# A change to a kernel

A Trainium2 kernel in raw Bass. Each change is traced through the code before it is run; then its result is given, and at the end why.

## The inputs

From the reference program:

~~~python
kernel_name = 'mk_adaln_attn_ffn_d1_seqx_r4_9fc849'
~~~

The reference program's inputs, by name, type and shape:

~~~text
x: float32 [8, 512, 256]
itok_B_0_7: int32 [8]
L0_cond_weight: float32 [8, 256, 256]
L0_cond_bias: float32 [8, 256]
L0_attn_W_Q: float32 [256, 256]
L0_attn_W_K: float32 [256, 256]
L0_attn_W_V: float32 [256, 256]
L0_attn_W_o: float32 [256, 256]
L0_cond2_wi: float32 [1024, 256]
L0_cond2_wo: float32 [256, 1024]
L0_cond2_common_wi_a: float32 [16, 256]
L0_cond2_common_wi_b: float32 [1024, 16]
L0_cond2_common_wo_a: float32 [16, 1024]
L0_cond2_common_wo_b: float32 [256, 16]
L0_cond2_experts_wi_a: float32 [8, 16, 256]
L0_cond2_experts_wi_b: float32 [8, 1024, 16]
L0_cond2_experts_wo_a: float32 [8, 16, 1024]
L0_cond2_experts_wo_b: float32 [8, 256, 16]
L0_ffn_w1: float32 [8, 256, 512]
L0_ffn_b1: float32 [8, 512]
L0_ffn_w2: float32 [8, 512, 512]
L0_ffn_b2: float32 [8, 512]
L0_ffn_w3: float32 [8, 512, 256]
L0_ffn_b3: float32 [8, 256]
L0_ffn_gate_w: float32 [256, 8]
L0_ffn_gate_b: float32 [8]
~~~

## The kernel

This version passes the check below. Parts that the changes do not touch are left out, as marked.

~~~python
from contextlib import ExitStack
import concourse.bass as bass
from concourse import mybir
F32 = mybir.dt.float32
F32R = mybir.dt.float32r
BF16 = mybir.dt.bfloat16
I32 = mybir.dt.int32
U32 = mybir.dt.uint32
ALU = mybir.AluOpType
ACT = mybir.ActivationFunctionType
AX = mybir.AxisListType
P = 128
B, S, D = 8, 512, 256
KD = D // P
TB = S // P
HEADS, DH = 16, 16
STRIP = 64
HC = HEADS * STRIP // P
PART = 32
F = 1024
KF = F // P
R = 16
RANK = 2 * R
COPIES = 4
LORA_LOADS, LORA_HIGHS, LORA_LOWS = 4, 6, 4
BASE_PIECES = 8
NE = 8
H = 512
KH = H // P
NT = B * TB
ROW = D + NE
AHEAD = 4
HIT_GROUP = NT // 4
TILES = (2 * B * S + NE * (P - 1)) // P
assert TILES % 2
TW = TILES + TILES % 2
ROUTE_REST = 3900
BIG = 1.0e30
W1_AT, W2_AT, W3_AT = 0, KD * H, KD * H + KH * H
W_ALL = W3_AT + KH * D
W_PIECE = 512
W_PIECES = W_ALL // W_PIECE
W_SLOTS = 3
RUN_AT = 2 * NT + NE
PV_BANK = 6
PAIRS = HEADS // 2
QUADS = PAIRS // 2
SCORE_CHUNKS = ((3,), (2, 0), (1,))
KEY_CHUNKS = ((0,), (3, 1), (2,))
CHUNKS = len(SCORE_CHUNKS)
PT_AT = {0: 0, 3: S, 1: S + P, 2: 2 * S}
PT_COLS = 2 * S + 2 * P
M_ROW = 32
MM_COLS = P + 2 * TB
M_LAG, ST_LAG, PV_LAG, NORM_LAG = 4, 5, 12, 20
STEPS = NORM_LAG + 2 + 6 * (QUADS - 2)
def chunk_at(n):
    return divmod(n, CHUNKS) if 0 <= n < PAIRS * CHUNKS else None
def every(n, period, count):
    return n // period if n % period == 0 and 0 <= n < period * count else None
def work_at(step):
    return (chunk_at(step), chunk_at(step - ST_LAG), every(step - M_LAG, CHUNKS, PAIRS),
            every(step - PV_LAG, 2 * CHUNKS, QUADS), every(step - NORM_LAG, 4 * CHUNKS, KD))
PT_SLOTS = 6
BEHIND = 8
HID_EARLY = 4
H_PIECES = 4
LOW_PIECES = 4
FILLERS = ([(("hid", j), k) for j in range(HID_EARLY, KF) for k in range(KD)] +
# ... lines 70 to 73 left out
FILL_COUNTS = [2] * 5 + [1] * 7 + [0] + [1] * 5 + [0, 1, 0, 1, 1, 1, 0] + [2] * 5 + [0, 1, 0, 1]
LORA_STEPS = {29: (0, 1), 30: (1, 2), 31: (2, 3), 32: (3, 4), 33: (4, 6)}
LOW_STEPS = {30: (0, 1), 32: (1, 2), 33: (2, 4)}
CAST_LAG = 9
def fillers_at(step, feeds, leads):
    first = sum(FILL_COUNTS[:step])
    return [(name, piece) for name, piece in FILLERS[first:first + FILL_COUNTS[step]]
            if (leads if name[0] == "next" else feeds)]
def opening(attends, feeds):
    quads = [[(w, 4 * c + pair) for pair in range(4)] for c in range(KD) for w in ("qs", "ks")]
    order = [] if feeds else [("cond", o) for o in range(KD)]
    order += [("q", 0), ("k", 0), ("x1t", 0), ("x1t", 1), ("q", 1), ("k", 1), ("v", 0)]
    order += quads[0] + [("low_i", 0)] + quads[1] + [("hid", 0), ("v", 1)] + quads[2] + [("hid", 1)] + quads[3]
    order += [("hid", j) for j in range(2, HID_EARLY)]
    ours = ("cond", "q", "k", "v", "qs", "ks")
    return [n for n in order if (attends if n[0] in ours else feeds)]
# ... lines 90 to 97 left out
    def take(name, kind):
        bank = rings[kind][turn[kind] % len(rings[kind])]
        turn[kind] += 1
        plan[name] = (bank, uses[bank])
        uses[bank] += 1
# ... lines 103 to 106 left out
        for half in range(2) if score is not None else ():
            take(("s", *score, half), "score")
        for half in range(2) if late is not None else ():
# ... lines 110 to 126 left out
    def __init__(self, b):
        first, end, last = (isinstance(b, int) and b == i for i in (0, B - 1, B))
        self.n = b
        self.b = None if last else b
        self.p = None if first else b - 1
        self.leads = not end and not last
        self.plan = (Round.first_plan if first else Round.end_plan if end else Round.last_plan if last
                     else Round.full_plan)
        self.opening = opening(not last, not first)
    def fillers(self, step):
        return fillers_at(step, self.p is not None, self.leads)
    def start(self, i, more=0):
        if isinstance(self.n, int) and self.n == 0:
            return more
        if isinstance(self.n, int) and self.n == B:
            return Round.total(i) - Round.last_uses[i] + more
        return self.n * Round.full_uses[i] + (Round.first_uses[i] - Round.full_uses[i] + more)
    @staticmethod
    def total(i):
        return Round.first_uses[i] + (B - 2) * Round.full_uses[i] + Round.end_uses[i] + Round.last_uses[i]
def build_kernel(nc, xT, x_cond_w, x_cond_b, itok, wq, wk, wv, wo, wi_t, wo_t, lora_at, lora_wb, lora_ao, lora_bo,
                 gate_w, gate_b, w_all, b1, b2, b3, ident, maskd, tri, sel, marks, swap, iota_r, iota_t,
                 tok, thr, out):
    hrows = nc.dram_tensor("hrows", [B * S, ROW], F32, kind="Internal").ap()
    wsplit = nc.dram_tensor("wsplit", [NE, P, 2, W_ALL], F32, kind="Internal").ap()
    out_rows = out.rearrange("b s d -> (b s) d")
    outer = ExitStack()
    part_a = ExitStack()
    with outer:
        def sb(name, shape, dt, ctx=outer):
            return ctx.enter_context(nc.sbuf_tensor(name, shape, dt))
        def sem(name):
            return outer.enter_context(nc.semaphore(name))
        bank = [outer.enter_context(nc.psum_tensor(f"bank{i}", [P, 512], F32)) for i in range(8)]
        id_f = sb("id_f", [P, P], F32)
        id_b = sb("id_b", [P, P], BF16)
        mask_b = sb("mask_b", [P, P], BF16)
        itok_sb = sb("itok_sb", [1, B], I32)
        gb_sb = sb("gb_sb", [P, NE], F32)
        logits = sb("logits", [P, NT, NE], F32)
        attn = ExitStack()
        with attn:
            q_sb = sb("q_sb", [P, HC, S], F32R, attn)
            k_sb = sb("k_sb", [P, HC, S], F32R, attn)
            v_sb = sb("v_sb", [P, TB, KD, 4, 3, DH], F32, attn)
            probs_t = sb("probs_t", [P, PT_SLOTS, PT_COLS], F32, attn)
            x_in = sb("x_in", [P, KD, S], F32, attn)
            cond_high = sb("cond_high", [P, KD, S], F32R, attn)
            cond_low = sb("cond_low", [P, KD, S], F32R, attn)
        with ExitStack() as weights:
            wst = sb("wst", [P, W_SLOTS, 2, W_ALL], F32R, weights)
        attn_space = sb("attn_space", [P, 2, 2, W_ALL], F32)
        behind_attn = sb("behind_attn", [P, BEHIND, S], F32)
        marks_sb = sb("marks_sb", [P, 3], F32, part_a)
        mm_sb = sb("mm_sb", [P, MM_COLS], F32R, part_a)
        id_r = sb("id_r", [P, P], F32R, part_a)
        swap_sb = sb("swap_sb", [P, P], F32, part_a)
        x1t = sb("x1t", [P, KD, S], F32, part_a)
        wc_sb = sb("wc_sb", [P, KD, D], F32, part_a)
        bc_sb = sb("bc_sb", [P, KD], F32, part_a)
        with ExitStack() as shared:
            wq_raw = sb("wq_raw", [P, KD, D], F32, shared)
        wq_low = sb("wq_low", [P, KD, D], F32R, part_a)
        wq_high = sb("wq_high", [P, KD, D], F32R, part_a)
# ... lines 191 to 200 left out
        nmax = sb("nmax", [P, 2, 2, TB], F32, part_a)
# ... lines 202 to 225 left out
        bo = sb("bo", [COPIES * RANK, D], F32R, part_a)
        with ExitStack() as shared:
            low_i = sb("low_i", [COPIES * RANK, S], F32R, shared)
        low_o = sb("low_o", [COPIES * RANK, S], F32R, part_a)
        with ExitStack() as shared:
            parts = sb("parts", [P, KD, 4, S], F32R, shared)
        hid_high = sb("hid_high", [P, KF, S], F32R, part_a)
        with ExitStack() as shared:
            sel_f = sb("sel_f", [P, 4, P], F32, shared)
        with ExitStack() as shared:
            wb_top = sb("wb_top", [COPIES * RANK, F], F32R, shared)
        hid_low = sb("hid_low", [P, KF, S], F32R, part_a)
        with ExitStack() as shared:
            mask_f = sb("mask_f", [P, P], F32, shared)
        with ExitStack() as shared:
            bo_top = sb("bo_top", [COPIES * RANK, D], F32R, shared)
            ao_raw = sb("ao_raw", [P, KF, RANK], F32, shared)
        x1_sb = sb("x1_sb", [P, TB, D], F32, part_a)
        h_sb = sb("h_sb", [P, TB, ROW], F32, part_a)
        gw_sb = sb("gw_sb", [P, KD, NE], F32, part_a)
        glog = sb("glog", [P, TB, NE], F32, part_a)
        gmax = sb("gmax", [P, TB], F32, part_a)
        gexp = sb("gexp", [P, TB, NE], F32, part_a)
# ... lines 249 to 322 left out
        full = [sem(f"bank{i}_filled") for i in range(8)]
        free = [sem(f"bank{i}_drained") for i in range(8)]
        s_itok = sem("s_itok")
        s_const = sem("s_const")
# ... lines 327 to 336 left out
        s_hid_high = sem("s_hid_high")
        s_in = sem("s_in")
        s_xres = sem("s_xres")
        s_lora = sem("s_lora")
        s_x1out = sem("s_x1out")
        s_hout = sem("s_hout")
        s_prep = sem("s_prep")
        s_prep_high = sem("s_prep_high")
        s_cond_high = sem("s_cond_high")
        s_idb = sem("s_idb")
        s_hi = sem("s_hi")
        s_mhigh = sem("s_mhigh")
        s_msplit = sem("s_msplit")
        s_pmask = sem("s_pmask")
        s_ot = sem("s_ot")
        s_vzero = sem("s_vzero")
        s_gneg = sem("s_gneg")
        s_gexp = sem("s_gexp")
        s_gchain = sem("s_gchain")
# ... lines 356 to 385 left out
        s_tick = sem("s_tick")
        s_add = sem("s_add")
        N_CONST, N_MID, N_RC = 5, 5, 5
        BX, BT1, BT2, BL1, BL2, BL3 = 0, 1, 2, 3, 4, 5
        block = outer.enter_context(nc.Block())
        def filled(eng, name, rd):
            i, k = rd.plan[name]
            eng.wait_ge(full[i], rd.start(i, k + 1))
        def drained(eng, name, rd):
            i, k = rd.plan[name]
            eng.wait_ge(free[i], rd.start(i, k + 2))
        def vacant(eng, name, rd, after=()):
            least = {rd.plan[name][0]: rd.plan[name][1] + 1}
            for other in after:
                i, k = rd.plan[other]
                least[i] = max(least.get(i, 0), k + 2)
            for i, v in least.items():
                eng.wait_ge(free[i], rd.start(i, v))
        def at(name, rd):
            return bank[rd.plan[name][0]]
        def done(ins, name, rd):
            ins.then_inc(full[rd.plan[name][0]], 1)
        def taken(ins, name, rd):
            ins.then_inc(free[rd.plan[name][0]], 1)
        def base_piece(n):
            if n < BASE_PIECES // 2:
                cols = slice(n % 2 * 512, (n % 2 + 1) * 512)
                return wi_high[:, n // 2, cols], wi_low[:, n // 2, cols], wi_raw[:, n // 2, cols]
            rows = slice(2 * (n - BASE_PIECES // 2), 2 * (n - BASE_PIECES // 2) + 2)
            return tuple(w[:, rows, :].rearrange("p j d -> p (j d)") for w in (wf_high, wf_low, wf_raw))
        def query_tiles(u):
            at_col = 0
            for i in SCORE_CHUNKS[u]:
                yield i, slice(at_col, at_col + (i + 1) * P)
                at_col += (i + 1) * P
        def key_tiles(u):
            at_col = 0
            for kb in KEY_CHUNKS[u]:
                yield kb, slice(at_col, at_col + S - kb * P)
                at_col += S - kb * P
        key_tiles_width = [sum(S - kb * P for kb in chunk) for chunk in KEY_CHUNKS]
        def m_parts(part):
            return (mm_sb[:, 0:P].rearrange("p (h c) -> p h c", h=2)[:, :, M_ROW:M_ROW + 2 * TB]
                    .rearrange("p h (i s) -> p h i s", s=2)[:, :, :, part])
        before_b = [Round.total(i) for i in range(8)]
        PRE_BANK, ID_BANK = 0, 1
        LEAD_BANKS = (3, 7)
# ... lines 433 to 439 left out
            def expert_of(b):
                return sp.value_load(itok_sb[0:1, bass.ds(b, 1)], min_val=0, max_val=NE - 1)
            def load_in(b, e):
                sp.dma_start(x_in[:, :, :], xT[bass.ds(b, 1), :, :, :].rearrange("o p k t -> (o p) k t")
                             ).then_inc(s_in, 16)
                sp.dma_start(wc_sb[:, :, :], x_cond_w[bass.ds(e, 1), :, :, :].rearrange("o p k t -> (o p) k t")
                             ).then_inc(s_in, 16)
                sp.dma_start(bc_sb[:, :], x_cond_b[bass.ds(e, 1), :, :].rearrange("o p k -> (o p) k")
                             ).then_inc(s_in, 16)
            def load_lora(e):
                sp.dma_start(at_raw[:, :, :], lora_at[bass.ds(e, 1), :, :, :].rearrange("o p k r -> (o p) k r")
                             ).then_inc(s_lora, 16)
                sp.dma_start(wb_raw[:, :], lora_wb[bass.ds(e, 1), :, :].rearrange("o r n -> (o r) n")
                             ).then_inc(s_lora, 16)
                sp.dma_start(ao_raw[:, :, :], lora_ao[bass.ds(e, 1), :, :, :].rearrange("o p k r -> (o p) k r")
                             ).then_inc(s_lora, 16)
                sp.dma_start(bo_raw[:, :], lora_bo[bass.ds(e, 1), :, :].rearrange("o r n -> (o r) n")
                             ).then_inc(s_lora, 16)
            def load_res(b):
                sp.dma_start(x1t[:, :, :], xT[bass.ds(b, 1), :, :, :].rearrange("o p k t -> (o p) k t")
                             ).then_inc(s_xres, 16)
            def value(rd, name, more):
                i, k = rd.plan[name]
                v = rd.start(i, k + more)
                return v if isinstance(v, int) else sp.snap(v)
            def wait_for(rd, sems, names, values):
                for name, v in zip(names, values):
                    sp.wait_ge(sems[rd.plan[name][0]], v)
                    sp.sem_inc(s_tick, 1)
# ... lines 469 to 565 left out
        def _(pe):
            for i in range(8):
                pe.sem_inc(free[i], 1)
            def mm(*a, **k):
                return nc.tensor.matmul(*a, **k)
# ... lines 571 to 575 left out
                def dst():
                    return at(n, rd)
# ... lines 578 to 695 left out
                        for k in range(KD):
                            ins = nc.tensor.transpose(dst()[:, u * D + k * P:u * D + (k + 1) * P],
                                                      x1t[:, k, t * P:(t + 1) * P], id_f[:, :])
                done(ins, n, rd)
            def turn(rd):
                b, p = rd.b, rd.p
                for n in rd.opening:
                    if p is None and n == ("q", 0):
                        pe.wait_ge(s_const, 16 * N_CONST)
                        pe.wait_ge(s_idb, 1)
                    if p is None and n == ("qs", 0):
                        pe.wait_ge(s_sel, 1)
                    product(rd, n)
                for step in range(STEPS):
                    if b is None:
                        for n_fill, piece in rd.fillers(step):
                            product(rd, n_fill, piece)
                        continue
                    score, late, m, quad, norm = work_at(step)
                    if score is not None:
                        g, u = score
                        if u == 0:
                            drained(pe, ("qs", g), rd)
                            drained(pe, ("ks", g), rd)
                        for half in range(2):
                            n = ("s", g, u, half)
                            vacant(pe, n, rd)
                            for c, (_, cols) in enumerate(query_tiles(u)):
                                mm(at(n, rd)[:, cols.stop - P:cols.stop], id_b[:, :], mask_b[:, :], start=(c == 0),
                                   stop=False, skip_group_check=True)
                        for c, (i, cols) in enumerate(query_tiles(u)):
                            for half in range(2):
                                n, r = ("s", g, u, half), STRIP * half
                                ins = mm(at(n, rd)[:, cols], q_sb[r:r + STRIP, g, i * P:(i + 1) * P],
                                         k_sb[r:r + STRIP, g, 0:(i + 1) * P], start=False, stop=True,
                                         skip_group_check=True)
                                if c == len(SCORE_CHUNKS[u]) - 1:
                                    done(ins, n, rd)
                    if late is not None:
                        g, u = late
                        if u == 0:
                            drained(pe, ("m", g), rd)
                        for half in range(2):
                            vacant(pe, ("st", g, u, half), rd)
# ... lines 740 to 746 left out
                    if m is not None:
                        n = ("m", m)
                        vacant(pe, n, rd)
                        pe.wait_ge(s_msplit, b * PAIRS + m + 1)
                        for i in range(TB):
                            ins = mm(at(n, rd)[:, i * P:(i + 1) * P], mm_sb[:, 2 * i:2 * i + P], id_r[:, :],
# ... lines 753 to 786 left out
            for t in range(NT):
                later = NT - t
                ins = mm(bank[PRE_BANK][:, (t + 1) * NE:(NT + 1) * NE].rearrange("p (t e) -> p t e", e=NE),
                         ones_b[:, :], hots[:, t, :].unsqueeze(1).to_broadcast([P, later, NE]),
                         start=False, stop=(t == NT - 1), skip_group_check=True)
            ins.then_inc(full[PRE_BANK], 1)
            pe.wait_ge(free[ID_BANK], before_b[ID_BANK] + 1)
            for n in range(2 * NT // HIT_GROUP):
# ... lines 795 to 803 left out
            def places(j):
                pe.load(s_regs, slots[0:1, bass.ds(j, 1), :].rearrange("p o d -> p (o d)"))
                return [pe.snap(reg, min_val=0, max_val=W_SLOTS - 1) for reg in s_regs[:3]]
            def place_of_tile(j):
                return pe.value_load(slots[0:1, j, 0:1], min_val=0, max_val=W_SLOTS - 1)
            def loads_until(j):
                return pe.value_load(nwait[0:1, bass.ds(j, 1)], min_val=16, max_val=16 * NE)
            def up(i, j):
                return before_c[i] + 1 + j
            def x_trans(j, buffer):
                pe.wait_ge(s_xg, 16 * j + 16)
                pe.wait_ge(free[BX], up(BX, j))
                for k in range(KD):
                    ins = nc.tensor.transpose(bank[BX][:, k * P:(k + 1) * P],
                                              xg[:, buffer, k * P:(k + 1) * P], id_f[:, :])
                ins.then_inc(full[BX], 1)
            def g_trans(j, g, s_g, bt):
                pe.wait_ge(s_g, j + 1)
                pe.wait_ge(free[bt], up(bt, j))
                for k in range(KH):
                    ins = nc.tensor.transpose(bank[bt][:, k * P:(k + 1) * P], g[:, k * P:(k + 1) * P], id_f[:, :])
                ins.then_inc(full[bt], 1)
            def dense(dst, high, low, where, first, width, ks):
                for k in range(ks):
                    cols = slice(first + k * width, first + (k + 1) * width)
                    w_h, w_l = (wst[:, bass.ds(where, 1), part, cols].rearrange("p o n -> p (o n)") for part in (0, 1))
                    mm(dst, high[:, k, :], w_h, start=(k == 0), stop=False)
                    mm(dst, high[:, k, :], w_l, start=False, stop=False)
                    ins = mm(dst, low[:, k, :], w_h, start=False, stop=(k == ks - 1))
                return ins
            def layer1(j, where, v_w):
                pe.wait_ge(s_w, v_w)
                pe.sem_inc(s_tick, 1)
                pe.wait_ge(free[BX], up(BX, j) + 1)
                dense(bank[BL1][:, :], xgt_high, xgt_low, where, W1_AT, H, KD).then_inc(full[BL1], 1)
            def layer2(j, where):
                pe.wait_ge(free[BT1], up(BT1, j) + 1)
                dense(bank[BL2][:, :], g1t_high, g1t_low, where, W2_AT, H, KH).then_inc(full[BL2], 1)
            def layer3(j, where):
                pe.wait_ge(free[BT2], up(BT2, j) + 1)
                pe.wait_ge(free[BL3], up(BL3, j))
                dense(bank[BL3][:, 0:D], g2t_high, g2t_low, where, W3_AT, D, KH).then_inc(full[BL3], 1)
# ... lines 846 to 863 left out
            def some(j):
                return 0 <= j < TILES
# ... lines 866 to 876 left out
        def _(act):
            act.sem_inc(s_x1out, 1)
            def cast(b, n):
                act.wait_ge(s_wpiece, b * (16 * W_PIECES) + 16 * (n + 1))
                nc.scalar.copy(w_high[:, :], w_rest[:, :]).then_inc(s_whigh, 1)
            def take(rd, n, piece=None):
                what, m = n
# ... lines 884 to 891 left out
                elif what in ("q", "k"):
                    filled(act, n, rd)
                    nc.scalar.copy(parts[:, m, 0 if what == "q" else 2, :], at(n, rd)[:, :]).then_inc(s_hi, 1)
                    return
                elif what == "v":
# ... lines 897 to 907 left out
                elif what == "x1t":
                    drained(act, n, rd)
                    nc.scalar.copy(x_high[:, m, :], x1t[:, m, :]).then_inc(s_x_high, 1)
                    return
                elif what == "low_i":
# ... lines 913 to 916 left out
                elif what == "low_o":
                    if piece < LOW_PIECES - 1:
                        return
                    filled(act, n, rd)
                    nc.scalar.activation(low_o[:, :], at(n, rd)[:, :], ACT.Identity, scale=2.0).then_inc(s_low_high, 1)
                    return
                elif what == "hid" and piece in (None, KD - 1):
# ... lines 924 to 929 left out
                elif what == "softmax":
                    act.wait_ge(s_gneg, p + 1)
                    nc.scalar.activation(gexp[:, :, :], gexp[:, :, :], ACT.Exp).then_inc(s_gexp, 1)
                    return
                elif what == "x1":
# ... lines 935 to 942 left out
            def lora_high(p, first, last):
                rest = slice(3 * RANK, COPIES * RANK)
                if first == 0:
                    act.wait_ge(s_lora, 16 * LORA_LOADS * (p + 1))
                if first == 4:
                    act.wait_ge(s_x1out, p * 16 + 1)
                for dst, src in ((at_cat[:, :, :, :], at_raw[:, :, :].unsqueeze(2).to_broadcast([P, KD, COPIES, RANK])),
                                 (wb_top[rest, :], wb_raw[rest, :]), (wb[0:3 * RANK, :], wb_raw[0:3 * RANK, :]),
                                 (ao_cat[:, :, :, :], ao_raw[:, :, :].unsqueeze(2).to_broadcast([P, KF, COPIES, RANK])),
                                 (bo_top[rest, :], bo_raw[rest, :]), (bo[0:3 * RANK, :], bo_raw[0:3 * RANK, :]))[first:last]:
                    nc.scalar.copy(dst, src).then_inc(s_lora_high, 1)
            def turn(rd):
                b, p = rd.b, rd.p
                for n in rd.opening:
                    if p is None and n == ("q", 0):
                        act.wait_ge(s_const, 16 * N_CONST)
                        nc.scalar.copy(id_b[:, :], id_f[:, :])
                        nc.scalar.copy(mask_b[:, :], mask_f[:, :]).then_inc(s_idb, 1)
                        act.wait_ge(s_vzero, 1)
                        nc.scalar.activation(wq_high[:, :, :], wq_raw[:, :, :], ACT.Identity, scale=DH ** -0.5
                                             ).then_inc(s_prep_high, 1)
                        nc.scalar.copy(wk_high[:, :, :], wk_raw[:, :, :]).then_inc(s_prep_high, 1)
                        nc.scalar.copy(wv_high[:, :, :], wv_raw[:, :, :]).then_inc(s_prep_high, 1)
                    if p is None and n == ("qs", 0):
                        act.wait_ge(s_sel_f, 48)
                        nc.scalar.copy(id_r[:, :], id_f[:, :])
                        nc.scalar.activation(mm_sb[:, :], sel_f[:, :, :].rearrange("p s c -> p (s c)")[:, 0:MM_COLS],
                                             ACT.Identity, scale=0.0)
                        nc.scalar.copy(sel_sb[:, :, :], sel_f[:, :, :]).then_inc(s_sel, 1)
                    take(rd, n)
                for step in range(STEPS):
# ... lines 974 to 978 left out
                    if late is not None:
                        g, u = late
                        if u == 0 and g >= 3:
                            filled(act, ("pv", (g - 3) // 2), rd)
                        for half in range(2):
                            n = ("st", g, u, half)
                            width = key_tiles_width[u]
                            filled(act, n, rd)
                            taken(nc.scalar.activation(probs_t[:, (2 * g + half) % PT_SLOTS, S * u:S * u + width],
                                                       at(n, rd)[:, 0:width], ACT.Exp), n, rd)
                    if m is not None and m % 2 == 0:
                        n = ("m", m)
                        filled(act, n, rd)
                        for half in range(2):
                            rows = slice(STRIP * half + M_ROW, STRIP * half + M_ROW + 2)
                            ins = nc.scalar.copy(q_sb[rows, m, :], at(n, rd)[rows, :])
                        taken(ins, n, rd)
                    for n_fill, piece in rd.fillers(step):
                        take(rd, n_fill, piece)
# ... lines 998 to 1010 left out
                    if p is None and step < BASE_PIECES:
                        if step == 0:
                            act.wait_ge(s_mid, 16 * N_MID)
                        high, _, raw = base_piece(step)
                        nc.scalar.copy(high, raw).then_inc(s_base_high, 1)
            turn(Round(0))
            for b in range(1, B - 1):
# ... lines 1018 to 1020 left out
            def gelu(j, z, g, s_z, s_g):
                act.wait_ge(s_z, j + 1)
                nc.scalar.activation(g[:, :], z[:, :], ACT.Gelu).then_inc(s_g, 1)
            def fl(i, j):
                return before_b[i] + (1 if i == PRE_BANK else 0) + 1 + j
            def high(j, i, dst, n, s_high):
                act.wait_ge(full[i], fl(i, j))
                nc.scalar.copy(dst[:, :, :].rearrange("p k t -> p (k t)"), bank[i][:, 0:n]).then_inc(s_high, 1)
            def step(p, has):
                if has(p):
                    gelu(p, z1, g1, s_z1, s_g1)
                if has(p + 1):
                    high(p + 1, BX, xgt_high, D, s_xh)
                if has(p - 1):
                    gelu(p - 1, z2, g2, s_z2, s_g2)
                if has(p):
                    high(p, BT1, g1t_high, H, s_g1h)
                if has(p - 1):
                    high(p - 1, BT2, g2t_high, H, s_g2h)
            def some(j):
                return 0 <= j < TILES
# ... lines 1042 to 1048 left out
        def _(dve):
            V = nc.vector
            dve.sem_inc(s_hout, 1)
            def low_part(rd, n):
                what, m = n
                p = rd.p
                if what == "x1t":
                    dve.wait_ge(s_x_high, p * KD + (m + 1))
                    V.tensor_tensor(x_low[:, m, :], x1t[:, m, :], x_high[:, m, :].bitcast(F32), ALU.subtract
                                    ).then_inc(s_x_low, 1)
            def lora_low(p, first, last):
                rest = slice(3 * RANK, COPIES * RANK)
                for highs, low, raw, high in ((1, at_cat[:, :, 2, :], at_raw[:, :, :], at_cat[:, :, 0, :]),
                                              (3, wb[rest, :], wb_raw[rest, :], wb_top[rest, :]),
                                              (4, ao_cat[:, :, 2, :], ao_raw[:, :, :], ao_cat[:, :, 0, :]),
                                              (6, bo[rest, :], bo_raw[rest, :], bo_top[rest, :]))[first:last]:
                    dve.wait_ge(s_lora_high, p * LORA_HIGHS + highs)
                    V.tensor_tensor(low, raw, high.bitcast(F32), ALU.subtract).then_inc(s_lora_low, 1)
            def take(rd, n, piece=None):
                what, m = n
# ... lines 1069 to 1114 left out
                elif what == "gate":
# ... lines 1116 to 1119 left out
                    V.tensor_copy(logits[:, bass.ds(p * TB, TB), :], glog[:, :, :])
                    V.tensor_reduce(gmax[:, :], glog[:, :, :], AX.X, ALU.max).then_inc(s_gchain, 1)
                    dve.wait_ge(s_gchain, p * 3 + 1)
                    V.tensor_tensor(gexp[:, :, :], glog[:, :, :], gmax[:, :].unsqueeze(2).to_broadcast([P, TB, NE]),
                                    ALU.subtract).then_inc(s_gneg, 1)
                    return
                elif what == "softmax":
                    dve.wait_ge(s_gexp, p + 1)
                    V.tensor_reduce(gsum[:, :], gexp[:, :, :], AX.X, ALU.add).then_inc(s_gchain, 1)
                    dve.wait_ge(s_gchain, p * 3 + 2)
                    V.reciprocal(ginv[:, :], gsum[:, :]).then_inc(s_gchain, 1)
                    dve.wait_ge(s_gchain, p * 3 + 3)
                    V.tensor_tensor(h_sb[:, :, D:ROW], gexp[:, :, :], ginv[:, :].unsqueeze(2).to_broadcast([P, TB, NE]),
                                    ALU.mult).then_inc(s_hdone, 1)
                    return
                else:
                    return
                taken(ins, n, rd)
            def turn(rd):
                b, p = rd.b, rd.p
                for before, n in zip([None] + rd.opening, rd.opening + [None]):
                    if p is None and n == ("qs", 0):
                        dve.wait_ge(s_sel_f, 48)
                    if p is None and n == ("q", 0):
                        for w, (low, raw, high) in enumerate(((wq_low, wq_raw, wq_high), (wk_low, wk_raw, wk_high),
                                                              (wv_low, wv_raw, wv_high))):
                            dve.wait_ge(s_prep_high, w + 1)
                            V.scalar_tensor_tensor(low[:, :, :], raw[:, :, :], DH ** -0.5 if w == 0 else 1.0,
                                                   high[:, :, :].bitcast(F32), ALU.mult, ALU.subtract).then_inc(s_prep, 1)
                    if n == ("low_i", 0):
                        low_part(rd, before)
                    if n is not None:
                        take(rd, n)
                    if before is not None and n != ("low_i", 0):
                        low_part(rd, before)
                for step in range(STEPS):
                    if b is None:
# ... lines 1157 to 1165 left out
                        V.scalar_tensor_tensor(ot_sb[:, quad // 2, :], at(n, rd)[:, :], marks_sb[:, 2:3],
                                               ot_sb[:, quad // 2, :], ALU.mult, ALU.add)
                        taken(V.scalar_tensor_tensor(sums[:, :], at(n, rd)[:, :], marks_sb[:, 1:2], sums[:, :],
                                                     ALU.mult, ALU.add), n, rd)
                    if score is not None:
                        g, u = score
                        for half in range(2):
                            n = ("s", g, u, half)
                            filled(dve, n, rd)
                            for i, cols in query_tiles(u):
                                ins = V.tensor_reduce(nmax[:, g % 2, half, i:i + 1], at(n, rd)[:, cols], AX.X, ALU.max,
                                                      negate=True)
                            taken(ins, n, rd)
                        if u == CHUNKS - 1:
                            drained(dve, ("s", g, u, 1), rd)
                            if g > 0:
                                filled(dve, ("m", g - 1), rd)
                            V.tensor_copy(m_parts(0), nmax[:, g % 2, :, :]).then_inc(s_mhigh, 1)
                            dve.wait_ge(s_mhigh, b * PAIRS + g + 1)
                            V.tensor_tensor(m_parts(1), nmax[:, g % 2, :, :], m_parts(0).bitcast(F32), ALU.subtract
                                            ).then_inc(s_msplit, 1)
                    if m is not None and m % 2 == 1:
                        n = ("m", m)
                        filled(dve, n, rd)
                        for half in range(2):
                            rows = slice(STRIP * half + M_ROW, STRIP * half + M_ROW + 2)
                            ins = V.tensor_copy(q_sb[rows, m, :], at(n, rd)[rows, :])
                        taken(ins, n, rd)
                    if norm is not None:
                        n = ("nn", norm)
                        filled(dve, n, rd)
                        taken(V.reciprocal(rt_sb[:, :], at(n, rd)[:, :]), n, rd)
                        drained(dve, n, rd)
                        V.tensor_tensor(ot_sb[:, norm, :], ot_sb[:, norm, :], rt_sb[:, :], ALU.mult).then_inc(s_ot, 1)
                    for n_fill, piece in rd.fillers(step - 1) if step > 0 else ():
                        take(rd, n_fill, piece)
                    if step in LOW_STEPS:
                        lora_low(b, *LOW_STEPS[step])
                    if p is None and 0 < step <= BASE_PIECES:
                        high, low, raw = base_piece(step - 1)
                        dve.wait_ge(s_base_high, step)
                        V.tensor_tensor(low, raw, high.bitcast(F32), ALU.subtract).then_inc(s_base_low, 1)
                if p is not None:
                    for n_fill, piece in rd.fillers(STEPS - 1):
# ... lines 1210 to 1216 left out
            def link(ins):
                links[0] += 1
                ins.then_inc(s_rchain, 1)
                dve.wait_ge(s_rchain, links[0])
            def over_e(ap):
                return ap.unsqueeze(2).to_broadcast([P, NT, NE])
            for i in range(8):
                dve.wait_ge(full[i], before_b[i])
                dve.wait_ge(free[i], before_b[i] + 1)
            dve.wait_ge(s_rconst, 16 * N_RC)
# ... lines 1227 to 1231 left out
            for c in range(2):
# ... lines 1233 to 1239 left out
                if c == 0:
                    link(V.scalar_tensor_tensor(lg2[:, :, :].rearrange("p t e -> p (t e)"),
                                                hot[0][:, :, :].rearrange("p t e -> p (t e)"), -BIG,
                                                logits[:, :, :].rearrange("p t e -> p (t e)"), ALU.mult, ALU.add))
            V.tensor_tensor(hots[:, :, :], hot[0][:, :, :], hot[1][:, :, :], ALU.add).then_inc(s_ohot, 1)
            dve.wait_ge(full[PRE_BANK], before_b[PRE_BANK] + 1)
            link(V.tensor_tensor(cmpt[:, :, :],
                                 bank[PRE_BANK][:, NT * NE:(NT + 1) * NE].unsqueeze(2).to_broadcast([P, NE, 2 * NT]),
# ... lines 1248 to 1253 left out
            V.scalar_tensor_tensor(pre[:, :, :], tbase[:, 0:NE].unsqueeze(1).to_broadcast([P, NT, NE]), float(P),
                                   bank[PRE_BANK][:, 0:NT * NE].rearrange("p (t e) -> p t e", e=NE),
                                   ALU.mult, ALU.add).then_inc(free[PRE_BANK], 1)
            dve.wait_ge(free[PRE_BANK], before_b[PRE_BANK] + 2)
            for c in range(2):
# ... lines 1259 to 1264 left out
            def by_tile(ap):
                return ap.unsqueeze(1).to_broadcast([1, TILES, NE])
            def by_row(ap):
                return ap.unsqueeze(1).to_broadcast([1, NE, NE])
            def by_col(ap):
                return ap.unsqueeze(2).to_broadcast([1, NE, NE])
# ... lines 1271 to 1321 left out
            def experts(j):
                dve.load(e_regs, etab[0:1, bass.ds(max(j, 0), 1) if isinstance(j, int) else bass.ds(j, 1), :]
                         .rearrange("p o d -> p (o d)"))
                e = [dve.snap(reg, min_val=0, max_val=NE - 1) for reg in e_regs]
                return [None] * -j + e if isinstance(j, int) and j < 0 else e
            def up(i, j):
                return before_c[i] + 1 + j
            def fl(i, j):
                return before_b[i] + (1 if i == PRE_BANK else 0) + 1 + j
            def low(j, i, dst, top, n, s_high):
                dve.wait_ge(s_high, j + 1)
                V.tensor_tensor(dst[:, :, :].rearrange("p k t -> p (k t)"), bank[i][:, 0:n],
                                top[:, :, :].rearrange("p k t -> p (k t)").bitcast(F32), ALU.subtract
                                ).then_inc(free[i], 1)
            def x_low_part(j, e, buffer):
                dve.wait_ge(s_xg, 16 * j + 16)
                V.tensor_copy(wsel[:, bass.ds(j, 1)],
                              xg[:, bass.ds(buffer, 1), bass.ds(e + D, 1)].rearrange("p o d -> p (o d)")).then_inc(s_wsel, 1)
                low(j, BX, xgt_low, xgt_high, D, s_xh)
            def add_bias(j, e, bl, z, bias, s_z):
                dve.wait_ge(full[bl], fl(bl, j))
                V.tensor_tensor(z[:, :], bank[bl][:, :], bias[:, bass.ds(e, 1), :].rearrange("p o n -> p (o n)"),
                                ALU.add).then_inc(s_z, 1)
# ... lines 1345 to 1365 left out
            def some(j):
                return 0 <= j < TILES
# ... lines 1368 to 1376 left out
        def _(pool):
            nc.gpsimd.memset(v_sb[:, :, :, :, 1, :].rearrange("p t k c d -> p (t k c) d"), 1.0).then_inc(s_vzero, 1)
            def allowed(rd, g, u, tiles):
                drained(pool, ("st", g, u, 1), rd)
                at_0, at_1 = (PT_AT[kb] // P for kb in tiles)
                for half in range(2):
                    blocks = probs_t[:, (2 * g + half) % PT_SLOTS, :].rearrange("p (n c) -> p n c", c=P)
                    diag = blocks[:, at_0:at_1 + 1:at_1 - at_0, :]
                    ins = nc.gpsimd.affine_select(diag, diag, [[0, 2], [1, P]], ALU.is_ge, 0.0, base=0,
                                                  channel_multiplier=-1)
                ins.then_inc(s_pmask, 1)
            def load_piece(b, piece):
                cols = slice(piece * W_PIECE, (piece + 1) * W_PIECE)
                if b or piece:
                    pool.wait_ge(s_wsplit, (b * W_PIECES + piece) * 32)
                pool.dma_start(w_rest[:, :], w_all[b:b + 1, :, cols].rearrange("o p n -> (o p) n")).then_inc(s_wpiece, 16)
            def split_piece(b, piece):
                n = b * W_PIECES + piece
                cols = slice(piece * W_PIECE, (piece + 1) * W_PIECE)
                pool.wait_ge(s_whigh, n + 1)
                nc.gpsimd.tensor_tensor(w_rest[:, :], w_rest[:, :], w_high[:, :].bitcast(F32), ALU.subtract
                                        ).then_inc(s_wlow, 1)
                pool.wait_ge(s_wlow, n + 1)
                for part, src in enumerate((w_high[:, :].bitcast(F32), w_rest[:, :])):
                    pool.dma_start(wsplit[b:b + 1, :, part, cols].rearrange("o p n -> (o p) n"), src
                                   ).then_inc(s_wsplit, 16)
# ... lines 1403 to 1421 left out
            def gather(j, vj1, buffer):
                nc.gpsimd.tensor_copy(gid[:, :], gather_id[:, bass.ds(j, 1)]).then_inc(s_gid, 1)
                pool.wait_ge(s_gid, vj1)
                pool.sem_inc(s_tick, 1)
                nc.gpsimd.indirect_dma_start(
                    xg[:, buffer, :], None, hrows,
                    bass.IndirectOffsetOnAxis(ap=gid[:, 0:1], axis=0),
                    bounds_check=B * S - 1, oob_is_err=False).then_inc(s_xg, 16)
            def scatter(j, vj1, buffer):
                nc.gpsimd.tensor_copy(sid[:, :], scatter_id[:, bass.ds(j, 1)]).then_inc(s_sid, 1)
                pool.wait_ge(s_sid, vj1)
                pool.wait_ge(s_y, vj1)
                pool.sem_inc(s_tick, 1)
                nc.gpsimd.indirect_dma_start(
                    out_rows, bass.IndirectOffsetOnAxis(ap=sid[:, 0:1], axis=0),
                    y_sb[:, buffer, :], None,
                    bounds_check=B * S - 1, oob_is_err=False, compute_op=ALU.add).then_inc(s_add, 16)
            def gid_free(v_row):
                pool.wait_ge(s_xg, v_row)
                pool.sem_inc(s_tick, 1)
            def xg_free(v_bank, v_sel):
                pool.wait_ge(full[BX], v_bank)
                pool.sem_inc(s_tick, 1)
                pool.wait_ge(s_wsel, v_sel)
                pool.sem_inc(s_tick, 1)
# ... lines 1447 to 1455 left out
            def turn(p, odd):
                v_added, v_done, v_wsel, v_next = (pool.snap(v) for v in (16 * (p - 2), p - 1, p + 2, p + 4))
                v_landed = pool.snap(16 * (p + 3))
                v_bx = pool.snap(p + (filled_x + 2))
                v_row, v_tile = pool.snap(p + 3), pool.snap(p - 2)
                xg_free(v_bx, v_wsel)
                gid_free(v_landed)
                gather(v_row, v_next, 1 - odd)
                pool.wait_ge(s_add, v_added)
                scatter(v_tile, v_done, odd)
# ... lines 1466 to 1476 left out
_OUTS = [((B, S, D), "float32")]
def kernel(**inputs):
# ... lines 1479 to 1482 left out
    def chunked(w):
        n, k, m = w.shape
        return w.reshape(n, k // P, P, m).transpose(0, 2, 1, 3)
    def get(name):
        return _np.asarray(inputs[name])
    def both(name):
        common, own = get("L0_cond2_common_" + name), get("L0_cond2_experts_" + name)
        return _np.stack([_np.concatenate([common, e], axis=common.shape.index(R)) for e in own])
    iota = _np.arange(P, dtype=_np.float32)
    data = {
# ... lines 1493 to 1503 left out
        "lora_wb": _np.tile(both("wi_b").transpose(0, 2, 1), (1, COPIES, 1)),
        "lora_ao": chunked(both("wo_a").transpose(0, 2, 1)),
        "lora_bo": _np.tile(both("wo_b").transpose(0, 2, 1), (1, COPIES, 1)),
        "gate_w": chunked(get("L0_ffn_gate_w")[None])[0],
        "gate_b": get("L0_ffn_gate_b").reshape(NE),
        "w_all": _np.concatenate([chunked(get("L0_ffn_" + n)).reshape(NE, P, -1) for n in ("w1", "w2", "w3")], axis=2),
        "b1": get("L0_ffn_b1").reshape(NE * H),
        "b2": get("L0_ffn_b2").reshape(NE * H),
        "b3": get("L0_ffn_b3").reshape(NE * D),
        "ident": _np.eye(P, dtype=_np.float32),
        "maskd": _np.triu(_np.full((P, P), -BIG, _np.float32), 1),
        "tri": _np.triu(_np.ones((P, P), _np.float32), 1),
        "sel": _np.stack([_np.tile(_np.kron(_np.eye(2), _np.kron(rows, _np.eye(DH))), (4, 1))
                          for rows in ([[1, 0, 0, 1]], [[0, 1, 0, 0]], [[1, 1, 0, 0]], [[0, 0, 0, 1]])],
                         axis=1).astype(_np.float32),
        "marks": _np.stack([(iota % STRIP // 2 == M_ROW // 2), (iota % PART < DH), (iota % PART >= DH)],
                           axis=1).astype(_np.float32),
        "swap": _np.kron(_np.eye(P // PART), _np.kron(_np.array([[0, 1], [1, 0]]), _np.eye(DH))).astype(_np.float32),
        "iota_r": _np.tile(iota, (P, 1)),
        "iota_t": _np.tile(_np.arange(TW, dtype=_np.float32), (P, 1)),
        "tok": (_np.arange(NT)[None, :] * P + _np.arange(P)[:, None] + 1).astype(_np.float32),
        "thr": _np.tile(_np.concatenate([_np.arange(2 * NT) * P, NE - _np.arange(NE), _np.tri(NE).reshape(-1),
# ... lines 1526 to 1529 left out
    for name, a in data.items():
        a = _np.ascontiguousarray(a)
        arrays[f"in_{name}"] = a
        args.append(nc.dram_tensor(f"in_{name}", a.shape, _mybir.dt.from_np(a.dtype), kind="ExternalInput").ap())
    for i, (shape, dtype) in enumerate(_OUTS):
        dt = _mybir.dt.from_np(_np.dtype(dtype))
        args.append(nc.dram_tensor(f"out_{i}", shape, dt, kind="ExternalOutput").ap())
# ... lines 1537 to 1540 left out
~~~

## The check

Each version is built for the chip and then run in the instruction-level simulator with its race detector on. The run must end, and the outputs must be finite and agree with the reference within bounds. A version can fail by a data race, a semaphore race, a deadlock, NaN or inf, wrong values, a read of memory that it has not written, or a refusal by the build. The simulator fills memory that was never written with NaN and refuses most reads of bytes that still belong to an earlier tile.

## Change 1, to the kernel above

~~~diff
--- before.py
+++ after.py
@@ -159,8 +159,6 @@
             return outer.enter_context(nc.semaphore(name))
         bank = [outer.enter_context(nc.psum_tensor(f"bank{i}", [P, 512], F32)) for i in range(8)]
         id_f = sb("id_f", [P, P], F32)
-        id_b = sb("id_b", [P, P], BF16)
-        mask_b = sb("mask_b", [P, P], BF16)
         itok_sb = sb("itok_sb", [1, B], I32)
         gb_sb = sb("gb_sb", [P, NE], F32)
         logits = sb("logits", [P, NT, NE], F32)
@@ -178,6 +176,7 @@
         attn_space = sb("attn_space", [P, 2, 2, W_ALL], F32)
         behind_attn = sb("behind_attn", [P, BEHIND, S], F32)
         marks_sb = sb("marks_sb", [P, 3], F32, part_a)
+        mask_w = sb("mask_w", [P, S], BF16, part_a)
         mm_sb = sb("mm_sb", [P, MM_COLS], F32R, part_a)
         id_r = sb("id_r", [P, P], F32R, part_a)
         swap_sb = sb("swap_sb", [P, P], F32, part_a)
@@ -232,11 +231,10 @@
         hid_high = sb("hid_high", [P, KF, S], F32R, part_a)
         with ExitStack() as shared:
             sel_f = sb("sel_f", [P, 4, P], F32, shared)
+            mask_f = sb("mask_f", [P, S], F32, shared)
         with ExitStack() as shared:
             wb_top = sb("wb_top", [COPIES * RANK, F], F32R, shared)
         hid_low = sb("hid_low", [P, KF, S], F32R, part_a)
-        with ExitStack() as shared:
-            mask_f = sb("mask_f", [P, P], F32, shared)
         with ExitStack() as shared:
             bo_top = sb("bo_top", [COPIES * RANK, D], F32R, shared)
             ao_raw = sb("ao_raw", [P, KF, RANK], F32, shared)
@@ -343,7 +341,7 @@
         s_prep = sem("s_prep")
         s_prep_high = sem("s_prep_high")
         s_cond_high = sem("s_cond_high")
-        s_idb = sem("s_idb")
+        s_mask = sem("s_mask")
         s_hi = sem("s_hi")
         s_mhigh = sem("s_mhigh")
         s_msplit = sem("s_msplit")
@@ -702,7 +700,6 @@
                 for n in rd.opening:
                     if p is None and n == ("q", 0):
                         pe.wait_ge(s_const, 16 * N_CONST)
-                        pe.wait_ge(s_idb, 1)
                     if p is None and n == ("qs", 0):
                         pe.wait_ge(s_sel, 1)
                     product(rd, n)
@@ -720,14 +717,11 @@
                         for half in range(2):
                             n = ("s", g, u, half)
                             vacant(pe, n, rd)
-                            for c, (_, cols) in enumerate(query_tiles(u)):
-                                mm(at(n, rd)[:, cols.stop - P:cols.stop], id_b[:, :], mask_b[:, :], start=(c == 0),
-                                   stop=False, skip_group_check=True)
                         for c, (i, cols) in enumerate(query_tiles(u)):
                             for half in range(2):
                                 n, r = ("s", g, u, half), STRIP * half
                                 ins = mm(at(n, rd)[:, cols], q_sb[r:r + STRIP, g, i * P:(i + 1) * P],
-                                         k_sb[r:r + STRIP, g, 0:(i + 1) * P], start=False, stop=True,
+                                         k_sb[r:r + STRIP, g, 0:(i + 1) * P], start=True, stop=True,
                                          skip_group_check=True)
                                 if c == len(SCORE_CHUNKS[u]) - 1:
                                     done(ins, n, rd)
@@ -956,10 +950,9 @@
                 for n in rd.opening:
                     if p is None and n == ("q", 0):
                         act.wait_ge(s_const, 16 * N_CONST)
-                        nc.scalar.copy(id_b[:, :], id_f[:, :])
-                        nc.scalar.copy(mask_b[:, :], mask_f[:, :]).then_inc(s_idb, 1)
+                        nc.scalar.copy(mask_w[:, :], mask_f[:, :]).then_inc(s_mask, 1)
                         act.wait_ge(s_vzero, 1)
-                        nc.scalar.activation(wq_high[:, :, :], wq_raw[:, :, :], ACT.Identity, scale=DH ** -0.5
+                        nc.scalar.activation(wq_high[:, :, :], wq_raw[:, :, :], ACT.Identity, scale=-DH ** -0.5
                                              ).then_inc(s_prep_high, 1)
                         nc.scalar.copy(wk_high[:, :, :], wk_raw[:, :, :]).then_inc(s_prep_high, 1)
                         nc.scalar.copy(wv_high[:, :, :], wv_raw[:, :, :]).then_inc(s_prep_high, 1)
@@ -985,7 +978,7 @@
                             width = key_tiles_width[u]
                             filled(act, n, rd)
                             taken(nc.scalar.activation(probs_t[:, (2 * g + half) % PT_SLOTS, S * u:S * u + width],
-                                                       at(n, rd)[:, 0:width], ACT.Exp), n, rd)
+                                                       at(n, rd)[:, 0:width], ACT.Exp, scale=-1.0), n, rd)
                     if m is not None and m % 2 == 0:
                         n = ("m", m)
                         filled(act, n, rd)
@@ -1140,11 +1133,12 @@
                 for before, n in zip([None] + rd.opening, rd.opening + [None]):
                     if p is None and n == ("qs", 0):
                         dve.wait_ge(s_sel_f, 48)
+                        dve.wait_ge(s_mask, 1)
                     if p is None and n == ("q", 0):
                         for w, (low, raw, high) in enumerate(((wq_low, wq_raw, wq_high), (wk_low, wk_raw, wk_high),
                                                               (wv_low, wv_raw, wv_high))):
                             dve.wait_ge(s_prep_high, w + 1)
-                            V.scalar_tensor_tensor(low[:, :, :], raw[:, :, :], DH ** -0.5 if w == 0 else 1.0,
+                            V.scalar_tensor_tensor(low[:, :, :], raw[:, :, :], -DH ** -0.5 if w == 0 else 1.0,
                                                    high[:, :, :].bitcast(F32), ALU.mult, ALU.subtract).then_inc(s_prep, 1)
                     if n == ("low_i", 0):
                         low_part(rd, before)
@@ -1172,18 +1166,20 @@
                         for half in range(2):
                             n = ("s", g, u, half)
                             filled(dve, n, rd)
+                            dve.sem_inc(s_tick, 1)
                             for i, cols in query_tiles(u):
-                                ins = V.tensor_reduce(nmax[:, g % 2, half, i:i + 1], at(n, rd)[:, cols], AX.X, ALU.max,
-                                                      negate=True)
+                                ins = V.tensor_tensor_reduce(at(n, rd)[:, cols], at(n, rd)[:, cols],
+                                                             mask_w[:, S - (i + 1) * P:S], 1.0, 2.0 * BIG,
+                                                             ALU.add, ALU.min, nmax[:, g % 2, half, i:i + 1])
                             taken(ins, n, rd)
                         if u == CHUNKS - 1:
                             drained(dve, ("s", g, u, 1), rd)
                             if g > 0:
                                 filled(dve, ("m", g - 1), rd)
-                            V.tensor_copy(m_parts(0), nmax[:, g % 2, :, :]).then_inc(s_mhigh, 1)
+                            V.tensor_scalar(m_parts(0), nmax[:, g % 2, :, :], -1.0, None, ALU.mult).then_inc(s_mhigh, 1)
                             dve.wait_ge(s_mhigh, b * PAIRS + g + 1)
-                            V.tensor_tensor(m_parts(1), nmax[:, g % 2, :, :], m_parts(0).bitcast(F32), ALU.subtract
-                                            ).then_inc(s_msplit, 1)
+                            V.scalar_tensor_tensor(m_parts(1), nmax[:, g % 2, :, :], -1.0, m_parts(0).bitcast(F32), ALU.mult,
+                                                   ALU.subtract).then_inc(s_msplit, 1)
                     if m is not None and m % 2 == 1:
                         n = ("m", m)
                         filled(dve, n, rd)
@@ -1511,7 +1507,8 @@
         "b2": get("L0_ffn_b2").reshape(NE * H),
         "b3": get("L0_ffn_b3").reshape(NE * D),
         "ident": _np.eye(P, dtype=_np.float32),
-        "maskd": _np.triu(_np.full((P, P), -BIG, _np.float32), 1),
+        "maskd": _np.concatenate([_np.zeros((P, S - P), _np.float32),
+                                  _np.triu(_np.full((P, P), BIG, _np.float32), 1)], axis=1),
         "tri": _np.triu(_np.ones((P, P), _np.float32), 1),
         "sel": _np.stack([_np.tile(_np.kron(_np.eye(2), _np.kron(rows, _np.eye(DH))), (4, 1))
                           for rows in ([[1, 0, 0, 1]], [[0, 1, 0, 0]], [[1, 1, 0, 0]], [[0, 0, 0, 1]])],
~~~

### Trace

**Step 1. The hunks in order.**
- `id_b` and `mask_b` go (256 B each per partition). `mask_w` [P, S] BF16 (1024 B) enters `part_a` after `marks_sb`.
- `mask_f` grows from [P, P] to [P, S] F32 (2048 B) and moves beside `sel_f`.
- `s_idb` becomes `s_mask`. PE loses `pe.wait_ge(s_idb, 1)`.
- The mask matmuls go; score matmuls take `start=True`.
- ACT copies `mask_f` to `mask_w`; the wq scale becomes negative; the late Exp gets `scale=-1.0`.
- DVE waits `s_mask`, and uses a negative scale for `wq_low`.
- The max reduction becomes `tensor_tensor_reduce`, in place in the score bank, with an `s_tick` increment before it.
- `m_parts(0)` and `m_parts(1)` take a factor of -1.
- `maskd` becomes 384 zero columns plus a +BIG triangle.

**Step 2. Does the sign algebra close?** `-DH ** -0.5` parses as -(16 ** -0.5) = -0.25, a power of two. ACT writes `wq_high` as rounded(-0.25 raw), and DVE computes `raw * -0.25 - high`, so both parts of q are negated and scores are -s. The minimum of -s + mask is -max(s). `tensor_scalar(..., -1.0, None, ALU.mult)` writes +max rounded to F32R, and `scalar_tensor_tensor` writes (nmax * -1) - high, the remainder. The late product is then -s + max, and Exp with `scale=-1.0` gives exp(s - max). All four sign sites agree. Both q copies ("m" even on ACT, odd on DVE) take the two parts of `mm_sb` from the bank, with no sign of their own.

**Step 3. Are the mask columns right?** For i = 3, cols 0:512 pair with `mask_w[:, 0:512]`. For chunk (2, 0), i = 2 has cols 0:384 with `mask_w[:, 128:512]`, and i = 0 has cols 384:512 with `mask_w[:, 384:512]`. For i = 1, cols 0:256 pair with `mask_w[:, 256:512]`. Widths agree, and the triangle always lies on the last 128 keys, the diagonal block. `triu(..., 1)` puts BIG where key > query, with the query on the partition. BIG in bf16 is finite, 2.0 * BIG = 2e30 is finite in fp32, and each row has an unmasked key, so the minimum is a real score.

**Step 4. Can `start=True` on every tile destroy data?** In chunk (2, 0), the i = 2 matmul writes columns 0:384 and the i = 0 matmul 384:512 of the same bank. The Trainium skill's PSUM page says `first_mm` clears the written-bits of the bank over the written quadrants but not the data. Each tile is one matmul with `stop=True`, and nothing accumulates afterwards, so the cleared bits are never consulted. Tile 2's values survive, and every column 0:512 is written. For u = 2, i = 1 writes 256 columns and only those are read.

**Step 5. Is the new DVE instruction legal?** in0 is PSUM fp32, in1 is SBUF bf16, the output is PSUM fp32, and the accumulator goes to `nmax` in SBUF. Only one tensor input is in PSUM, which the skill's PSUM page requires of VectorE, and the PSUM write is a 4-byte dtype. Only one SBUF tensor input exists, so no quadrant mismatch arises. Output and in0 are the same access pattern; each element is read before its own result is written, and a PSUM operand excludes the two-port mode that splits a stream. The argument order (out, in0, in1, scale, scalar, op0, op1, accumulator) is consistent with the values passed; the builder's signature itself is not printed.

**Step 6. Does the in-place write race with PE or ACT?** DVE starts after `filled(dve, n, rd)`, and `done` sits on the last matmul of that half, so all matmuls of the bank are complete (they finish in order). PE returns to the bank only through `vacant`, which waits for the `taken` increment on the last reduce. For chunk (2, 0) the i = 2 write precedes the i = 0 instruction in the DVE FIFO, and the increment is on the latter. Score banks are plan slots with use counts, so no other engine holds them in between. `dve.sem_inc(s_tick, 1)` adds 8*8*3*2 = 384 counts to a semaphore with no printed waiter.

**Step 7. Is `nmax` complete before it is read?** At u = 2, `drained(dve, ("s", g, u, 1), rd)` waits for the increment of the final reduce. The writes for u = 0 and 1 and for half 0 lie earlier in the same queue and have their own `taken` increments or are followed by one. The second split instruction still waits `s_mhigh`, and `filled(dve, ("m", g - 1), rd)` still guards the overwrite of `mm_sb`.

**Step 8. Who writes `mask_w` before its first read?** ACT at ("q", 0) of round 0 waits `s_const` 80, copies 512 columns, and increments `s_mask`. DVE waits `s_mask` 1 before ("qs", 0), in the same first round, ahead of every score step. `mask_w` stays allocated for all of part A, and is written once.

**Step 9. Does the moved `mask_f` collide?** The region after `hid_high` holds `sel_f` at 0:2048, `mask_f` at 2048:4096, then by reuse `wb_top` (4096 B) and `hid_low` (16384 B). `wb_top` is written by ACT `lora_high` from step 29 of round 0, long after ACT's own mask copy; between them ACT waits on banks that depend on DVE scores, and DVE had waited `s_mask`. `hid_low` belongs to feeding rounds, from round 1. The DMA has landed because ACT waits all five constants. Its issuing line is left out; a full-slice load matches [P, S] on both sides. `sel_f` and `mask_f` share one stack, so they do not overlap.

**Step 10. Does `mask_w` collide with `wst`?** `attn` sums to 81920 B, equal to `attn_space` + `behind_attn` (65536 + 16384). `wst` is 98304 B, so slot 2 reaches 16384 B into `part_a`, over `mask_w`. Its neighbours there include `x1t`, which the last round still transposes after attention is over, so a slot 2 load must already follow that; DVE's last mask read lies before round B - 1's last "m", "st" and "pv" work, on which that `x1t` depends. The load's lines are left out. The later buffers move 1024 B outward relative to `wst`, which only removes overlap. Net growth is 512 B; the total cannot be formed.

**Step 11. What did the removed wait protect?** `s_idb` covered only `id_b` and `mask_b`. Their printed readers are all gone, and `id_f` remains covered by `s_const`. ACT's counters `s_prep_high` keep their three increments, so DVE's waits `w + 1` still match. Readers in left-out lines cannot be checked.

**Step 12. Weighing.** No fault was found in signs, ordering, lifetimes or operands. The riskiest access is the in-place PSUM write by `tensor_tensor_reduce`, closed by `taken(ins, n, rd)` on the last reduce together with PE's `vacant`. What remains open is the unseen loads and the builder's acceptance of the new instruction. The forecast is a pass.

Verdict before the run: it passes the check (chance of passing: 83 in 100).

### Result

The version passed the check. It also gave the right result on a Trainium2 chip.

## Why change 1 passed

A near version failed with a data race:

~~~text
RaceCondition: Single-core race (core 0)
WRITE(ao_raw) without proper synchronization with prior op WRITE(mask_f) that updates s_const to 80, but this WRITE only waited on s_const >= 0. Both are SDMA packets (numbered per (queue, engine) ring, over the whole run, in the order their producers registered them): prior is packets on HWDGE queue of SP (qSPDynamicHW) engines 0,1,2,3,4,5,6,7,8,9,10,11,12,13,14,15 (#8 on engine 0); current is packets on HWDGE queue of SP (qSPDynamicHW) engines 0,1,2,3,4,5,6,7,8,9,10,11,12,13,14,15 (#15 on engine 0): same ring (engine 0), but no packet from #8 up to (not including) #15 carries DMB or WB, and  [cut]
[cut]
~~~

From that version to this one:

~~~diff
--- before.py
+++ after.py
@@ -232,9 +232,8 @@
         with ExitStack() as shared:
             sel_f = sb("sel_f", [P, 4, P], F32, shared)
+            mask_f = sb("mask_f", [P, S], F32, shared)
         with ExitStack() as shared:
             wb_top = sb("wb_top", [COPIES * RANK, F], F32R, shared)
         hid_low = sb("hid_low", [P, KF, S], F32R, part_a)
-        with ExitStack() as shared:
-            mask_f = sb("mask_f", [P, S], F32, shared)
         with ExitStack() as shared:
             bo_top = sb("bo_top", [COPIES * RANK, D], F32R, shared)
~~~

The place most easily broken is the widened `mask_f`. At [P, S] F32 it takes 2048 B per partition, where the earlier [P, P] took 512 B.

In the near version it stood in its own `shared` stack after `hid_low`. The next stack starts at the same address: `bo_top` takes 1024 B, then `ao_raw` (8 * 32 * 4 = 1024 B). The wide mask therefore covered both. The earlier 512 B reached only half of `bo_top`, which ACT writes late in `lora_high`.

`ao_raw`, however, is filled by a DMA in `load_lora`. The message names that pair: the write of `ao_raw` had waited only for `s_const >= 0` after the write of `mask_f`, on one SP ring with no barrier between. The Trainium skill's DMA page states the rule: one ring does not order two writes, and only the completion semaphore does.

In this version `mask_f` follows `sel_f` in one stack, at bytes 2048 to 4096 of the region reused by `wb_top` and `hid_low`. ACT writes `wb_top` in the printed `lora_high`, and the lines that write `hid_low` are left out. ACT itself reads the mask, after `act.wait_ge(s_const, 16 * N_CONST)`, before it writes `wb_top`; `hid_low` belongs to later rounds. No DMA-filled buffer printed shares those bytes.

The trace in hindsight. Step 9 decided it: it listed what reuses the new place of `mask_f` in part A and ordered the writers after the mask copy. It did not ask why the old place would fail, and `ao_raw` is not mentioned.

One detail in step 9 is false: "`wb_top` is written by ACT `lora_high` from step 29". `LORA_STEPS` gives entry (0, 1), `at_cat`, at 29; `wb_top` is entry (1, 2), at step 30. The ordering stands.

Steps 9 and 10 rested partly on left-out lines: the mask load, the call of `lora_high`, and the `wst` loads. Step 2 also rested on the left-out lines of the late product, and step 5 left open the builder's signature for `tensor_tensor_reduce`. The pass settles these for this version, and the reported chip run gave the right result.

To carry over. When a staging buffer in a reused stack is widened, add up in bytes which later buffers it now covers, and check whether any of them is filled by a DMA that does not wait for the earlier load's completion semaphore.
